# Decoder layer: attention, selective state-space scan and table-coded gated feed-forward

A Trainium2 kernel in raw Bass, and a series of changes to it. Each change is traced through the code, then its result is given.

The first stage runs four blocks `b` of sixteen state groups `n`, each of four units `et`: ACT prepares scaled inputs and decays, PE transposes each unit's scaled inputs, DVE scans, Pool applies the C rows and each finished group is stored or summed into DRAM by DMA. Between the units, tables such as `ATT_AT`, `PROJ_AT` and `RES_AT` place the attention of chunk `b` and the preparation of the next block at fixed `(n, et)` steps. The buffer `x_sb` holds one chunk, which SP loads, DVE's `residual` updates, ACT normalizes with Pool's `rstd` and `shift`, and SP stores. The second stage gates and normalizes the rows and decodes the feed-forward weights through a sixteen-entry table. Each engine issues its own stream in program order, and counting semaphores order the engines, the PSUM banks and the ring slots.

## The inputs

The reference program's inputs, by name, type and shape:

~~~text
x: float32 [4, 512, 512]
ctx_1024: float32 [4, 512, 256]
L0_attn_weight_qkv: float32 [768, 512]
L0_attn_weight_proj: float32 [512, 512]
L0_xattn_in_proj_w: float32 [512, 256]
L0_xattn_conv_w: float32 [512, 4]
L0_xattn_conv_b: float32 [512]
L0_xattn_x_proj_w: float32 [48, 512]
L0_xattn_dt_proj_w: float32 [512, 16]
L0_xattn_dt_proj_b: float32 [512]
L0_xattn_A_log: float32 [512, 16]
L0_xattn_D: float32 [512]
L0_ffn_lut: float32 [16]
L0_ffn_gate_idx: int32 [1376, 512]
L0_ffn_up_idx: int32 [1376, 512]
L0_ffn_down_idx: int32 [512, 1376]
~~~

## The kernel

This version passes the check below. Parts that the changes do not touch are left out, as marked.

~~~python
import concourse.bass as bass
from concourse import mybir
from contextlib import ExitStack
S, L, H = 4, 512, 512
QT, HD = 4, 32
DM, DI, DS, DR, TAPS = 256, 512, 16, 16, 4
P = 128
LQ = L // S
ET = DI // P
HT = H // P
CR = 4
DR_RING = 8
SR = 3
GR = 4
NB = 4
F = 1376
FT = -(-F // P)
FLAST = F - (FT - 1) * P
EPS = 1e-5
MASKED = -1e30
def decoder_kernel(nc, xT, x, ctxT, wqkvT, wpT, ipT, chan, xpT, dtT, lut, idx, ident_c, headsum_c, spread_c,
                   pick_c, out):
    f32, bf16, i32 = mybir.dt.float32, mybir.dt.bfloat16, mybir.dt.int32
    ALU, ACT, AX = mybir.AluOpType, mybir.ActivationFunctionType, mybir.AxisListType
    x1_scratch = nc.dram_tensor("x1_scratch", [S, L, H], f32, kind="Internal").ap()
    y_scratch = nc.dram_tensor("y_scratch", [S, DI, L], f32, kind="Internal").ap()
    y2_scratch = nc.dram_tensor("y2_scratch", [S, DI, L], f32, kind="Internal").ap()
    c_scratch = nc.dram_tensor("c_scratch", [S, DS, L], f32, kind="Internal").ap()
    x2_scratch = nc.dram_tensor("x2_scratch", [S, L, H], f32, kind="Internal").ap()
    wd_scratch = nc.dram_tensor("wd_scratch", [FT, P, H], f32, kind="Internal").ap()
    top = ExitStack()
    with top:
        def sem(name, ctx=top):
            return ctx.enter_context(nc.semaphore(name))
        ident = top.enter_context(nc.sbuf_tensor("ident", [P, P], f32))
        banks = top.enter_context(nc.psum_tensor("banks", [P, 8, 512], f32))
        stats = top.enter_context(nc.sbuf_tensor("stats", [P, 4, 6], f32))
        meanvar = top.enter_context(nc.sbuf_tensor("meanvar", [P, 4, 2], f32))
        vareps = top.enter_context(nc.sbuf_tensor("vareps", [P, 4], f32))
        rstd = top.enter_context(nc.sbuf_tensor("rstd", [P, 4], f32))
        shift = top.enter_context(nc.sbuf_tensor("shift", [P, 4], f32))
        minus_half = top.enter_context(nc.sbuf_tensor("minus_half", [P, 4], f32))
# ... lines 43 to 45 left out
def layer(nc, top, ident, banks, ln, xT, x, ctxT, wqkvT, wpT, ipT, chan, xpT, dtT, ident_c, x1_scratch,
          y_scratch, y2_scratch, c_scratch, lut, idx, x2_scratch, wd_scratch, out):
    f32, f32r, i32 = mybir.dt.float32, mybir.dt.float32r, mybir.dt.int32
    ALU, ACT, AX = mybir.AluOpType, mybir.ActivationFunctionType, mybir.AxisListType
    stats, meanvar, vareps, rstd, shift, minus_half = ln
    def sem(name):
        return top.enter_context(nc.semaphore(name))
    NH = 4 * QT
    scan_buffers, row_buffers, ffn_buffers = ExitStack(), ExitStack(), ExitStack()
    with scan_buffers as ctx:
        def sb(name, shape, dt=f32):
            return ctx.enter_context(nc.sbuf_tensor(name, shape, dt))
# ... lines 58 to 80 left out
        BT = sb("BT", [P, 2, S, DS])
# ... lines 82 to 87 left out
    ROW = HT * L
    with row_buffers as ctx:
        ctx.enter_context(nc.sbuf_tensor("rows_at", [P, 40 + 2 * ROW], f32))
        rows_in = ctx.enter_context(nc.sbuf_tensor("rows_in", [P, S - 1, 2 * ROW], f32))
    with ffn_buffers as ctx:
        def sb(name, shape, dt=f32):
            return ctx.enter_context(nc.sbuf_tensor(name, shape, dt))
# ... lines 95 to 111 left out
        skip_d = lambda et: ch[:, et, TAPS + 2:TAPS + 3]
        a_log = ch[:, :, TAPS + 3:TAPS + 3 + DS]
        (ip_in, ch_in, ident_in, wqkv_in, wp_in, w_in, ctx_in, xT_in, x_in, negA_ready, setup_done, mask_ready, half_ready,
         inproj_out, xp_ready, tap_ready, u_ready, xproj_out, bc_ready, bt_out, bt_ready, dt_out, abs_ready, expneg_ready, log_ready,
         rounded_ready, rest_ready, base_ready, delta_ready, uT_out,
         uT_ready, deltaT_out, duT_ready, scaled_ready, decay_ready, dbu_out, scan_ready, hc_ready, skip_ready, y_init,
         odd_first, kv_out, kv_ready, q_out, prod_ready, score_ready, max_ready, sub_ready, exp_ready, sum_ready,
         inv_ready, prob_ready, pv_step, att_out, attT_ready, proj_out, res_ready, stat_ready, mv_ready, ve_ready,
         rstd_ready, mean_rstd_ready, shift_ready, x1_ready, c_stored, x1_out, y_out) = [sem(n) for n in (
             "ip_in ch_in ident_in wqkv_in wp_in w_in ctx_in xT_in x_in negA_ready setup_done mask_ready half_ready "
             "inproj_out xp_ready tap_ready u_ready xproj_out bc_ready bt_out bt_ready dt_out abs_ready expneg_ready log_ready rounded_ready rest_ready base_ready delta_ready uT_out "
             "uT_ready deltaT_out duT_ready scaled_ready decay_ready dbu_out scan_ready hc_ready skip_ready y_init "
             "odd_first kv_out kv_ready q_out prod_ready score_ready max_ready sub_ready exp_ready sum_ready "
             "inv_ready prob_ready pv_step att_out attT_ready proj_out res_ready stat_ready mv_ready ve_ready "
             "rstd_ready mean_rstd_ready shift_ready x1_ready c_stored x1_out y_out").split()]
        added = [sem(f"added{r}") for r in range(GR)]
        crep_in = [sem(f"crep_in{r}") for r in range(CR)]
        UN = DS * ET
        UNITS = S * UN
        N_W = 3
        DOWN = (3, 2, 1)
        N_ROW = len(DOWN)
        nth = lambda s: S - 1 - s
        PV = [(i, j) for i in DOWN for j in range(i + 1)]
        N_PV = len(PV)
        pv_done = lambda i: sum(k + 1 for k in DOWN if k >= i)
        DT_JOBS = lambda m: [(kind, m, e + d) for e in (0, 2) for kind in ("dt", "expneg") for d in (0, 1)]
        RAMP_JOBS = ([("in", 0, et) for et in range(ET)] + [("kv", 0, 0), ("xp", 0, 0), ("kv", 0, 1), ("kv", 0, 2)] + DT_JOBS(0)
                     + [("bt", 0, 0), ("kv", 0, 3)] + [("uT", 0, lc) for lc in range(S)] + [("q", 0, 3)]
                     + [("dT", 0, lc) for lc in range(S)] + [("q", 0, 2), ("q", 0, 1)])
        NEXT_AT = {(0, 0): ("in", 0), (0, 1): ("in", 1), (0, 2): ("in", 2), (0, 3): ("in", 3),
                   (4, 2): ("kv", 0), (4, 3): ("kv", 1), (6, 0): ("kv", 2), (6, 1): ("kv", 3),
                   (7, 1): ("uT", 2), (7, 2): ("uT", 3), (8, 0): ("dt", 0), (8, 1): ("dt", 1),
                   (10, 0): ("dt", 2), (10, 1): ("dt", 3), (12, 0): ("q", 3), (12, 1): ("q", 2), (12, 2): ("q", 1),
                   (12, 3): ("dT", 0), (13, 0): ("dT", 1), (13, 1): ("dT", 2), (13, 2): ("dT", 3)}
        ALSO_AT = {(4, 1): ("xp", 0), (6, 1): ("bt", 0), (7, 0): ("uT", 0)}
        THEN_AT = {(7, 0): ("uT", 1)}
        ATT_ORDER = (3, 0, 2, 1)
        ATT_AT = {(3, 0): 3, (3, 1): 0, (4, 1): 2, (6, 0): 1}
        LAST_ATT_AT = {(3, 0): 3, (3, 1): 0, (4, 0): 2, (5, 0): 1}
        att_nth = ATT_ORDER.index
        PROJ_AT = {(14, 1): 3, (14, 2): 2, (14, 3): 1, (15, 0): 0}
        LAST_PROJ_AT = {(5, 1): 3, (5, 3): 2, (6, 1): 1, (6, 3): 0}
        def jobs_of(b, n, et):
            out = []
            att_at = ATT_AT if b + 1 < S else LAST_ATT_AT
            if (n, et) in att_at:
                out.append(("att", b, att_at[n, et]))
            if b + 1 < S:
                for table in (ALSO_AT, NEXT_AT, THEN_AT):
                    if (n, et) in table:
                        kind, i = table[n, et]
                        out.append((kind, b + 1, i))
                        if kind == "dt" and i % 2:
                            out += [("expneg", b + 1, i - 1), ("expneg", b + 1, i)]
            proj_at = PROJ_AT if b + 1 < S else LAST_PROJ_AT
            if (n, et) in proj_at:
                out.append(("proj", b, proj_at[n, et]))
            return out
        ORDERED = RAMP_JOBS + [job for b in range(S) for n in range(DS) for et in range(ET) for job in jobs_of(b, n, et)]
        N_RAMP = len(RAMP_JOBS)
        BANK = [at % 8 if at < N_RAMP else NB + at % (8 - NB) for at in range(len(ORDERED))]
        bank_of = lambda job: BANK[ORDERED.index(job)]
        def group_sum(g):
            if g % DS == 1:
                return odd_first, 16 * (g // DS) + 16
            return added[g % GR], 16 * sum(i % DS != 1 for i in range(g % GR, g + 1, GR))
        y_rows = y_scratch.rearrange("b (p t) l -> p b (t l)", p=P)
        y2_rows = y2_scratch.rearrange("b (p t) l -> p b (t l)", p=P)
        group = lambda g: state[:, g % GR].rearrange("p t l -> p (t l)")
        def freed(job):
            kind, m, i = job
            return {"in": (tap_ready, (TAPS - 1) * (ET * m + i + 1)),
                    "kv": (kv_ready, S * m + i + 1), "q": (prod_ready, N_ROW * m + nth(i) + 1),
                    "xp": (bc_ready, m + 1), "bt": (bt_ready, m + 1), "dt": (base_ready, ET * m + i + 1),
                    "expneg": (delta_ready, ET * m + i + 1), "uT": (uT_ready, S * m + i + 1),
                    "dT": (duT_ready, S * m + i + 1), "att": (attT_ready, S * m + att_nth(i) + 1),
                    "proj": (res_ready, S * m + nth(i) + 1)}[kind]
        def bank_freed(job):
            at = ORDERED.index(job)
            before = [ORDERED[i] for i in range(at) if BANK[i] == BANK[at]]
            return freed(before[-1]) if before else ()
        def ramp_freed(bank):
            return freed([ORDERED[i] for i in range(N_RAMP) if BANK[i] == bank][-1])
# ... lines 196 to 201 left out
        WD, HG, HTILE = FT * H, 512, FT * P
# ... lines 203 to 227 left out
        TT = S * L // P
        GT = 4
        TB = S * L // 512
        RR = 4
        LEAF_ROLE = [0, 1, 2, 3, 1, 3, 2, 4]
        MUX = [(0, 1, 1), (2, 3, 1), (0, 2, 2), (1, 3, 1), (2, 4, 1), (1, 2, 2), (0, 1, 3)]
        MUX_LEAVES = [2, 4, 4, 6, 7, 7, 7]
        MUX_AFTER = {2: 2, 5: 5, 6: 6}
        LEAF_AFTER = {4: 1, 5: 2, 6: 3}
        LEAF_AFTER_LAST = {1: 5, 2: 4, 3: 6}
        ROLES = [(None, 0, 1, 3, 2), (None, 2, 3, 1, 0)]
        def buffer(role, c, parity):
            return leaf[:, ROLES[parity][role], :] if role else w32[:, c, :]
        NORMS = [(0, range(S)), (1, range(S)), (2, range(S)), (3, (0, 1)), (3, (2, 3))]
        def sum_bank(b, lt):
            return (4, 0, 4)[b] + lt if b < 3 else 6 + lt % 2
        ORDER = [("split", 4), ("split", 5), ("norm", 0), ("norm", 1), ("split", 6), ("norm", 2), ("norm", 3),
# ... lines 245 to 248 left out
        with nc.Block() as block:
            @block.sync
            def _(sp):
                def load_ctx(m):
                    if m:
                        sp.wait_ge(inproj_out, ET * m)
                    sp.dma_start(ctx_sb[:], ctxT.rearrange("(t p) (b l) -> p t b l", p=P, b=S)[:, :, m, :])\
                        .then_inc(ctx_in, 16)
                def load_xT(c):
                    if c:
                        sp.wait_ge(q_out, N_ROW * c)
                        sp.wait_ge(kv_out, S * c)
                    for t in range(HT):
                        source = xT.rearrange("(t p) (s c l) -> t p s c l", p=P, s=S, c=S)[t, :, :, c, :]
                        sp.dma_start(xT_sb[:, t], source).then_inc(xT_in, 16)
                def load_x(c):
                    if c:
                        sp.wait_ge(x1_out, 16 * c)
                    sp.dma_start(x_sb[:], x.rearrange("s (c p) h -> p s c h", p=P)[:, :, c, :]).then_inc(x_in, 16)
                def store_c(m):
                    sp.wait_ge(bc_ready, m + 1)
                    sp.dma_start(c_scratch[m], c_rows).then_inc(c_stored, 16)
# ... lines 271 to 278 left out
                def store_x1(c):
                    sp.wait_ge(x1_ready, S * c + S)
                    sp.dma_start(x1_scratch.rearrange("s (c p) h -> p s c h", p=P)[:, :, c, :], x_sb[:])\
                        .then_inc(x1_out, 16)
                def store_skip(m):
                    sp.wait_ge(skip_ready, ET * m + ET)
                    sp.dma_start(y_rows[:, m], u[:].rearrange("p t l -> p (t l)")).then_inc(y_init, 16)
                def store_first_odd(m):
                    sp.wait_ge(hc_ready, UN * m + 2 * ET)
                    sp.dma_start(y2_rows[:, m], group(DS * m + 1)).then_inc(odd_first, 16)
                def load_idx(f, c):
                    sp.dma_start(idx_sb[:, c, :], idx[f, :, c * H:(c + 1) * H]).then_inc(idx_in[c], 16)
                def next_idx(f, c):
                    sp.wait_ge(mux_ready, f * 21 + 7 * c + 7)
                    load_idx(f + 1, c)
                def store_x2(b):
                    sp.wait_ge(x2_ready, b * 4 + 4)
                    sp.dma_start(x2_scratch[b].rearrange("(t p) h -> p t h", p=P), x1b[b]).then_inc(x2_out[b], 16)
                def store_wd(f):
                    sp.wait_ge(mux_ready, f * 21 + 21)
                    sp.dma_start(wd_scratch[f], w32[:, 2, :]).then_inc(wd_stored, 16)
                def load_row(b):
                    sp.wait_ge(y_out, 16 * b + 16)
                    sp.dma_start(x1b[b], x1_scratch[b].rearrange("(t p) h -> p t h", p=P)).then_inc(x1_in[b], 16)
                    sp.dma_start(yb[b], y_scratch[b].rearrange("(p t) l -> p t l", p=P)).then_inc(y_in[b], 16)
                sp.dma_start(ip[:], ipT.rearrange("(t p) n -> p t n", p=P)).then_inc(ip_in, 16)
                load_ctx(0)
                load_xT(0)
                sp.dma_start(wqkv[:], wqkvT.rearrange("(t p) n -> p t n", p=P)).then_inc(wqkv_in, 16)
                load_ctx(1)
                sp.dma_start(wp[:], wpT.rearrange("(t p) n -> p t n", p=P)).then_inc(wp_in, 16)
                load_x(0)
                store_c(0)
                for g in range(CR - 1):
                    repeat_c(g)
                store_skip(0)
                for b in range(S):
                    for n in range(DS):
                        g = DS * b + n + CR - 1
                        if n == 0 and b == 0:
                            load_xT(1)
                        if n == 3 and b:
                            store_x1(b - 1)
                        if n == 2 and b + 2 < S:
                            load_ctx(b + 2)
                        if n == 5 and b:
                            load_x(b)
                        if n == 6 and b + 1 < S:
                            store_c(b + 1)
                        if n == 13 and b + 2 < S:
                            load_xT(b + 2)
                        if n == 13 and b + 1 < S:
                            store_skip(b + 1)
                        if g < DS * S:
                            repeat_c(g)
                        if n == 2:
                            store_first_odd(b)
                        if b == S - 1 and n == 10:
                            store_x1(b)
                        if b == S - 1 and n == 12:
                            sp.wait_ge(x1_out, 16 * S)
                            sp.dma_start(table[:], lut.to_broadcast([P, 16])).then_inc(lut_in, 16)
                            load_idx(0, 0)
                        if b == S - 1 and n >= 12 and n - 12 < S - 1:
                            load_row(n - 12)
                load_idx(0, 1)
                load_idx(0, 2)
                store_x2(0)
                next_idx(0, 0)
                load_row(S - 1)
                store_x2(1)
                next_idx(0, 1)
                store_x2(2)
                next_idx(0, 2)
                store_wd(0)
                store_x2(3)
                with sp.Fori(1, FT - 1) as f:
                    for c in range(3):
                        next_idx(f, c)
                    store_wd(f)
                store_wd(FT - 1)
                sp.wait_ge(wd_stored, 16 * FT)
                sp.wait_ge(wlo_ready, 2 * FT)
                for f in range(FT):
# ... lines 363 to 380 left out
            def _(pe):
# ... lines 382 to 397 left out
                def project_q(c, s, bank):
                    for t in range(HT):
                        last = mm(banks[:, bank, :], xT_sb[:, t, s, :], wqkv[:, t, 0:QT * P],
                                  start=t == 0, stop=t == HT - 1)
                    last.then_inc(q_out, 1)
# ... lines 403 to 409 left out
                def b_transposed(m, bank):
                    pe.wait_ge(bc_ready, m + 1)
                    for lc in range(S):
                        last = nc.tensor.transpose(banks[:, bank, lc * DS:(lc + 1) * DS],
                                                   b_rows[:, lc * LQ:(lc + 1) * LQ], ident[0:DS, 0:DS])
                    last.then_inc(bt_out, 1)
                def delta_mm(m, et, bank):
                    pe.wait_ge(bc_ready, m + 1)
                    mm(banks[:, bank, :], dt_w[2 * DS:3 * DS + 1, et * P:(et + 1) * P], dt_ones, start=True, stop=True)\
                        .then_inc(dt_out, 1)
                def u_transposed(m, lc, bank):
                    pe.wait_ge(u_ready, ET * m + ET)
                    for et in range(ET):
                        last = nc.tensor.transpose(banks[:, bank, et * P:(et + 1) * P],
                                                   u[:, et, lc * LQ:(lc + 1) * LQ], ident[:])
                    last.then_inc(uT_out, 1)
# ... lines 426 to 451 left out
                def do_job(job):
# ... lines 453 to 458 left out
                    if kind == "in":
                        in_proj(m, i, bank)
                    elif kind == "kv":
                        project_kv(m, i, bank)
                    elif kind == "q":
                        project_q(m, i, bank)
                    elif kind == "xp":
                        x_proj(m, bank)
                    elif kind == "bt":
                        b_transposed(m, bank)
                    elif kind == "dt":
                        delta_mm(m, i, bank)
                    elif kind == "uT":
                        u_transposed(m, i, bank)
                    elif kind == "dT":
                        delta_transposed(m, i, bank)
                    elif kind == "att":
                        attention_transposed(m, i, bank)
                    else:
# ... lines 478 to 573 left out
            def _(act):
                A = nc.scalar.activation
# ... lines 576 to 612 left out
                def keep_bt(m):
                    act.wait_ge(bt_out, m + 1)
                    A(BT[:, m % 2].rearrange("p c n -> p (c n)"), banks[:, bank_of(("bt", m, 0)), 0:S * DS], ACT.Copy)\
                        .then_inc(bt_ready, 1)
# ... lines 617 to 638 left out
                def skip_term(m):
                    act.wait_ge(xproj_out, m + 1)
                    act.wait_ge(uT_out, S * m + S)
                    for et in range(ET):
                        A(u[:, et, :], u[:, et, :], ACT.Copy, scale=skip_d(et)).then_inc(skip_ready, 1)
                def exp_scores(c):
                    act.wait_ge(sub_ready, c + 1)
                    A(prob[:], prob[:], ACT.Exp, scale=float(HD) ** -0.5).then_inc(exp_ready, 1)
                def keep_attT(c, s):
                    if s == S - 1 and c:
                        act.wait_ge(proj_out, S * c)
                    act.wait_ge(att_out, S * c + att_nth(s) + 1)
                    if s:
                        A(attT[:, s].rearrange("p t l -> p (t l)"), banks[:, bank_of(("att", c, s)), :], ACT.Copy)\
                            .then_inc(attT_ready, 1)
                    else:
                        A(attT[:, 0, 0, :], banks[:, bank_of(("att", c, s)), 0:LQ], ACT.Copy).then_inc(attT_ready, 1)
                def normalized(c):
                    act.wait_ge(shift_ready, c + 1)
                    for s in range(S):
                        A(x_sb[:, s, :], x_sb[:, s, :], ACT.Identity, bias=shift[:, s:s + 1], scale=rstd[:, s:s + 1])\
                            .then_inc(x1_ready, 1)
                def scale_input(g):
                    m, n = divmod(g, DS)
                    if n == 0:
                        act.wait_ge(duT_ready, S * m + S)
                        act.wait_ge(bt_ready, m + 1)
                    if g >= SR:
                        act.wait_ge(dbu_out, ET * (g - SR) + ET)
                    for lc in range(S):
                        A(scaled[:, g % SR, lc, :], duT[m % 2][:, lc, :], ACT.Copy, scale=BT[:, m % 2, lc, n:n + 1])\
                            .then_inc(scaled_ready, 1)
                def decays(g):
                    m, n = divmod(g, DS)
                    for et in range(ET):
                        k = ET * g + et
                        if n == 0:
                            act.wait_ge(delta_ready, ET * m + et + 1)
                        if k >= DR_RING:
                            act.wait_ge(scan_ready, k - DR_RING + 1)
                        A(decay[:, k % DR_RING, :], delta[m % 2][:, et, :], ACT.Exp, scale=negA[:, et, n:n + 1])\
                            .then_inc(decay_ready, 1)
                for et in range(ET):
                    keep_in(0, et)
                silu_u(0)
                keep_kv(0, 0)
                keep_bc(0)
                keep_kv(0, 1)
                keep_kv(0, 2)
                softplus_parts(0, (0, 1))
                softplus_parts(0, (2, 3))
                keep_bt(0)
                keep_kv(0, 3)
                keep_uT(0)
                scale_input(0)
                decays(0)
                scale_input(1)
                decays(1)
                exp_scores(0)
                skip_term(0)
                for b in range(S):
                    more = b + 1 < S
                    m = c = b + 1
                    for n in range(DS):
                        g = DS * b + n + 2
                        if g < DS * S:
                            scale_input(g)
                            decays(g)
                        if n == 0 and b:
                            normalized(b - 1)
                        if n == 2:
                            keep_attT(b, 3)
                            keep_attT(b, 0)
                        elif n == (4 if more else 3):
                            keep_attT(b, 2)
                        elif n == (5 if more else 4):
                            keep_attT(b, 1)
                        if n == 8 and not more:
                            normalized(b)
                        if more:
                            if n == 0:
                                for et in range(ET):
                                    keep_in(m, et)
                            elif n == 2:
                                silu_u(m)
                            elif n == 4:
                                keep_bc(m)
                                keep_kv(c, 0)
                                keep_kv(c, 1)
                            elif n == 5:
                                keep_kv(c, 2)
                                keep_kv(c, 3)
                                keep_bt(m)
                            elif n == 6:
                                keep_uT(m)
                            elif n == 7:
                                softplus_parts(m, (0, 1))
                            elif n == 9:
                                softplus_parts(m, (2, 3))
                            elif n == 10:
                                skip_term(m)
                            elif n == 13:
                                exp_scores(c)
                def gates(b):
                    act.wait_ge(x1_in[b], 16)
                    act.wait_ge(*((res_ready, S * S), (scan_ready, UNITS), (x2lo_ready, 4), (dbu_out, UNITS))[b])
                    if b < 3:
                        for t in range(4):
                            A(banks[:, sum_bank(b, t), :], x1b[b][:, t, :], ACT.Silu).then_inc(gate_ready, 1)
                    else:
                        A(last_gate, x1b[b], ACT.Silu).then_inc(gate_ready, 1)
                def norm_apply(i):
                    b, lts = NORMS[i]
                    act.wait_ge(shift2_ready, i + 1)
                    for lt in lts:
                        A(x1b[b][:, lt, :], banks[:, sum_bank(b, lt), :], ACT.Identity, bias=shift[:, lt:lt + 1],
                          scale=rstd[:, lt:lt + 1]).then_inc(x2_ready, 1)
                def x2T_hi(b):
                    if b:
                        act.wait_ge(x2_out[b - 1], 16)
                    for ht in range(HT):
                        act.wait_ge(x2T_out, b * 4 + ht + 1)
                        A(x2T[:, b, 0, ht, :], banks[:, sum_bank(b, ht), :], ACT.Copy).then_inc(x2hi_ready, 1)
                def leaves(f, c, par, js=range(7), first=False):
                    n7 = f * 21 + 7 * c
                    parity = (par + c) % 2
                    act.wait_ge(bits_ready, f * 9 + 3 * c + 1)
                    for j in js:
                        if j == 0:
                            if not first:
                                if c < 2:
                                    act.wait_ge(wlo_ready, f * 2 + c - 1)
                                else:
                                    act.wait_ge(wd_stored, f * 16)
                        elif j in LEAF_AFTER:
                            act.wait_ge(mux_ready, n7 + LEAF_AFTER[j])
                        elif not (first and c == 0):
                            act.wait_ge(mux_ready, n7 - 7 + LEAF_AFTER_LAST[j])
                        A(buffer(LEAF_ROLE[j], c, parity), bit0[:, parity, :], ACT.Identity,
                          bias=table[:, 2 * j:2 * j + 1], scale=table_gap[:, j:j + 1]).then_inc(leaf_ready, 1)
                        if j == 3 and c:
                            act.wait_ge(mux_ready, n7)
# ... lines 781 to 783 left out
                def silus(f, tb):
                    act.wait_ge(gate_up_out, f * 4 + tb + 1)
                    if not isinstance(f, int) or f or tb >= 2:
                        act.wait_ge(h_ready, f * 4 + tb - 1)
                    A(silu[:, tb % 2, :], banks[:, 2 * tb, :], ACT.Silu).then_inc(silu_ready, 1)
# ... lines 789 to 817 left out
                def tile(f, par):
                    for c in range(3):
                        leaves(f + 1, c, par)
                        silus(f, c)
                    silus(f, 3)
# ... lines 823 to 846 left out
            def _(dve):
                V = nc.vector
# ... lines 849 to 878 left out
                def row_maximum(c):
                    dve.wait_ge(score_ready, N_ROW * c + N_ROW)
                    V.tensor_reduce(rowmax[:], score[:].rearrange("p i j h -> p i h j"), AX.X, ALU.max)\
                        .then_inc(max_ready, 1)
# ... lines 883 to 979 left out
                def norm_shift(i):
                    cols = slice(NORMS[i][1][0], NORMS[i][1][-1] + 1)
                    dve.wait_ge(rstd2_ready, i + 1)
                    V.scalar_tensor_tensor(shift[:, cols], meanvar[:, cols, 0], -1.0, rstd[:, cols],
                                           ALU.mult, ALU.mult).then_inc(shift2_ready, 1)
                def x2T_lo(b):
                    for ht in range(HT):
                        dve.wait_ge(x2hi_ready, b * 4 + ht + 1)
                        V.tensor_tensor(x2T[:, b, 1, ht, :], banks[:, sum_bank(b, ht), :],
                                        x2T[:, b, 0, ht, :].bitcast(f32), ALU.subtract).then_inc(x2lo_ready, 1)
                def inner(f, tb):
                    dve.wait_ge(silu_ready, f * 4 + tb + 1)
                    V.tensor_tensor(hT[:, f, tb * 512:(tb + 1) * 512], silu[:, tb % 2, :],
                                    banks[:, 2 * tb + 1, :], ALU.mult).then_inc(h_ready, 1)
                V.memset(score[:], MASKED).then_inc(mask_ready, 1)
                dve.wait_ge(mask_ready, 1)
                V.memset(score[:, 0, 0, :], 0.0).then_inc(setup_done, 1)
                V.memset(bc_dt[2 * DS:4 * DS, :], 1.0).then_inc(setup_done, 1)
                dve.wait_ge(ch_in, 16)
                for et in range(ET):
                    earlier_taps(0, et)
                dve.wait_ge(negA_ready, 1)
                V.tensor_scalar(negA[:], negA[:], -1.0, None, ALU.mult).then_inc(setup_done, 1)
                dve.wait_ge(setup_done, 3)
                softplus(0, (0, 1))
                softplus(0, (2, 3))
                head_products(0, 3)
                head_sums(0, 3)
                for lc in range(S):
                    du_product(0, lc)
                head_products(0, 2)
                head_sums(0, 2)
                head_products(0, 1)
                head_sums(0, 1)
                row_maximum(0)
                QK_AT = {(11, 2): 3, (11, 3): 2, (12, 1): 1}
                SUMS_AT = {(11, 3): 3, (12, 0): 2, (12, 2): 1}
                DU_AT = {(12, 3): 0, (13, 0): 1, (13, 1): 2, (13, 2): 3}
                RES_AT = {(14, 1): 3, (14, 2): 2, (15, 0): 1, (15, 1): 0}
                LAST_RES_AT = {(5, 2): 3, (6, 0): 2, (6, 2): 1, (7, 0): 0}
                for b in range(S):
                    more = b + 1 < S
                    m = c = b + 1
                    for n in range(DS):
                        for et in range(ET):
                            at = (n, et)
                            scan(UN * b + ET * n + et)
                            if b == 0 and at == (0, 1):
                                row_inverse(0)
                            if more:
                                if n == 1:
                                    earlier_taps(m, et)
                                if at in QK_AT:
                                    head_products(c, QK_AT[at])
                                if at in SUMS_AT:
                                    head_sums(c, SUMS_AT[at])
                                if at in ((9, 0), (11, 0)):
                                    softplus(m, (0, 1) if n == 9 else (2, 3))
                                if at in DU_AT:
                                    du_product(m, DU_AT[at])
                                if at == (12, 3):
                                    row_maximum(c)
                                if at == (14, 2):
                                    row_inverse(c)
                            res_at = RES_AT if more else LAST_RES_AT
                            if at in res_at:
                                residual(b, res_at[at])
                            if not more and at == (15, 1):
                                gate_y(0)
                norm_stats(0)
                gate_y(1)
                dve.wait_ge(lut_in, 16)
                pairs = table[:].rearrange("p (j two) -> p j two", two=2)
                V.tensor_tensor(table_gap[:], pairs[:, :, 1], pairs[:, :, 0], ALU.subtract).then_inc(gap_ready, 1)
                for k in range(3):
                    take_bit(k, 0, 0, 0)
                norm_shift(0)
                select(0, 0, 0)
# ... lines 1058 to 1080 left out
                def tile(f, par, last=False):
                    for c in range(3):
                        select(f + 1, c, par, last=last and c == 2)
                        inner(f, c)
                    inner(f, 3)
# ... lines 1086 to 1120 left out
            def _(pool):
                G = nc.gpsimd
                def softmax_difference(c):
                    pool.wait_ge(max_ready, c + 1)
                    if c:
                        pool.wait_ge(pv_step, N_PV * c)
                    G.tensor_tensor(prob[:], score[:], rowmax[:].unsqueeze(2).to_broadcast([P, S, S, NH]),
                                    ALU.subtract).then_inc(sub_ready, 1)
                def softmax_quotient(c):
                    pool.wait_ge(inv_ready, c + 1)
                    G.tensor_tensor(prob[:], prob[:], rowinv[:].unsqueeze(2).to_broadcast([P, S, S, NH]), ALU.mult)\
                        .then_inc(prob_ready, 1)
                def weighted_values(c, at):
                    i, j = PV[at]
                    buf = prod_a if i in (3, 1) else prod_b
                    if at == 0:
                        pool.wait_ge(prob_ready, c + 1)
                    if i < 2 and j == 0:
# ... lines 1139 to 1160 left out
                def add_odd_sum(b):
                    pool.wait_ge(*group_sum(DS * b + DS - 2))
                    pool.wait_ge(*group_sum(DS * b + DS - 1))
                    pool.dma_start(y_rows[:, b], y2_rows[:, b], accum_op=ALU.add, max_dma_last_dim=4 * ET * L)\
                        .then_inc(y_out, 16)
                def norm_factors(c):
                    pool.wait_ge(mv_ready, S * c + S)
                    G.tensor_scalar(vareps[:], meanvar[:, :, 1], EPS, None, ALU.add).then_inc(ve_ready, 1)
                    pool.wait_ge(ve_ready, c + 1)
                    if c:
                        pool.wait_ge(x1_ready, S * c)
                    G.tensor_tensor(rstd[:], vareps[:], minus_half[:], ALU.pow).then_inc(rstd_ready, 1)
                    pool.wait_ge(rstd_ready, c + 1)
                    G.tensor_tensor(shift[:], meanvar[:, :, 0], rstd[:], ALU.mult).then_inc(mean_rstd_ready, 1)
                    pool.wait_ge(mean_rstd_ready, c + 1)
                    G.tensor_scalar(shift[:], shift[:], -1.0, None, ALU.mult).then_inc(shift_ready, 1)
                G.memset(minus_half[:], -0.5).then_inc(half_ready, 1)
                pool.wait_ge(half_ready, 1)
                softmax_difference(0)
                for b in range(S):
                    more = b + 1 < S
                    c = b + 1
                    for n in range(DS):
                        for et in range(ET):
                            at = (n, et)
                            k = UN * b + ET * n + et
                            output_product(k)
                            if et == 1 and k >= ET:
                                add_group(k // ET - 1)
                            if k == 2:
                                softmax_quotient(0)
                            w = k - 3 if b == 0 else k - UN * b
                            if 0 <= w < 7:
                                weighted_values(b, w)
                            if at in ((2, 3), (3, 0)):
                                weighted_values(b, 7 + n - 2)
                            if b and at == (4, 0):
                                add_odd_sum(b - 1)
                            if more:
                                if at == (12, 3):
                                    softmax_difference(c)
                                elif at == (14, 2):
                                    softmax_quotient(c)
                            if at == ((15, 2) if more else (7, 1)):
                                norm_factors(b)
                def stage2_rstd(i):
                    b, lts = NORMS[i]
                    cols = slice(lts[0], lts[-1] + 1)
                    pool.wait_ge(ve2_ready, i + 1)
                    pool.wait_ge(*((x2_ready, 4 * b + lts[0]) if i else (x1_ready, S * S)))
                    G.tensor_tensor(rstd[:, cols], vareps[:, cols], minus_half[:, cols], ALU.pow)\
                        .then_inc(rstd2_ready, 1)
                def gate_y(b):
                    pool.wait_ge(gate_ready, 4 * b + 1)
                    pool.wait_ge(y_in[b], 16)
                    G.tensor_tensor(yb[b], yb[b], last_gate, ALU.mult).then_inc(gated, 1)
                def top_and_leaf7(f, c, par):
                    parity = (par + c) % 2
                    pool.wait_ge(idx_in[c], f * 16 + 16)
                    if not (isinstance(f, int) and f == 0 and c == 0):
                        pool.wait_ge(mux_ready, f * 21 + 7 * c)
                    G.tensor_tensor(pool_wait_here[:, 0:1], minus_half[:, 0:1], minus_half[:, 0:1], ALU.add)
                    G.tensor_scalar(bits[:, 2, :], idx_sb[:, c, :], 8, None, ALU.is_ge).then_inc(top_ready, 1)
                    pool.wait_ge(bits_ready, f * 9 + 3 * c + 1)
                    G.tensor_tensor(pool_wait_here[:, 1:2], minus_half[:, 0:1], minus_half[:, 0:1], ALU.add)
                    G.tensor_scalar(buffer(4, c, parity), bit0[:, parity, :], table_gap[:, 7:8], table[:, 14:15],
                                    ALU.mult, ALU.add).then_inc(leaf7_ready, 1)
                def low_part(f, c, par):
                    if c:
                        pool.wait_ge(whi_ready, f * 2 + c)
                        G.tensor_tensor(wgu[:, par, c - 1, 1, :], w32[:, c - 1, :],
                                        wgu[:, par, c - 1, 0, :].bitcast(f32), ALU.subtract).then_inc(wlo_ready, 1)
                add_group(DS * S - 1)
                stage2_rstd(0)
                pool.wait_ge(gap_ready, 1)
                top_and_leaf7(0, 0, 0)
                top_and_leaf7(0, 1, 0)
                add_odd_sum(S - 1)
                stage2_rstd(1)
                low_part(0, 1, 0)
                top_and_leaf7(0, 2, 0)
                low_part(0, 2, 0)
# ... lines 1243 to 1251 left out
                def tile(f, par):
                    for c in range(3):
                        top_and_leaf7(f, c, par)
                        low_part(f, c, par)
# ... lines 1256 to 1267 left out
def kernel(**inputs):
# ... lines 1269 to 1272 left out
    def arr(name):
        return np.asarray(inputs[name])
# ... lines 1275 to 1281 left out
    def tiles(w):
        return np.concatenate([w, w[:FT * P - F]], axis=0).reshape(FT, P, H)
# ... lines 1284 to 1294 left out
    pick = np.tile(np.eye(32), (3, 1)).astype(ml_dtypes.bfloat16)
# ... lines 1296 to 1314 left out
    for name, a in arrays.items():
        a = arrays[name] = np.ascontiguousarray(a)
        args[name] = nc.dram_tensor(f"in_{name}", a.shape, mybir.dt.from_np(a.dtype), kind="ExternalInput").ap()
    out = nc.dram_tensor("out_0", (S, L, H), mybir.dt.float32, kind="ExternalOutput").ap()
# ... lines 1319 to 1322 left out
~~~

## The check

Each version is built for the chip and then run in the instruction-level simulator with its race detector on. The run must end, and the outputs must be finite and agree with the reference within bounds. A version can fail by a data race (a PSUM bank conflict among them), a semaphore race, a deadlock, NaN or inf, wrong values, a read of memory that it has not written, or a refusal by the build. The simulator fills memory that was never written with NaN and refuses most reads of bytes that still belong to an earlier tile.

## Change 1, to the kernel above

~~~diff
--- before.py
+++ after.py
@@ -1201,7 +1201,7 @@
                                     softmax_difference(c)
                                 elif at == (14, 2):
                                     softmax_quotient(c)
-                            if at == ((15, 2) if more else (7, 1)):
+                            if at == ((15, 0) if more else (7, 0)):
                                 norm_factors(b)
                 def stage2_rstd(i):
                     b, lts = NORMS[i]
~~~

Pool calls `norm_factors(b)` at (15, 0) instead of (15, 2), and at (7, 0) instead of (7, 1) in the last block. Two things are to be checked: whether DVE's residuals can bring `mv_ready` to `S * c + S` while Pool waits there with its later `output_product` calls unissued, and whether `rstd` and `shift` are overwritten only after the previous chunk's `normalized` has read them.

`norm_factors` waits `mv_ready` >= `S * c + S`, and the last residual it needs, row 0, stands at (15, 1) in `RES_AT` and at (7, 0) in `LAST_RES_AT`. When Pool stops at (15, 0) it has issued the block's products through unit 60, and DVE must still scan unit 61 before `residual(b, 0)`. Units 60 to 63 share group 15, whose slot `g % GR` was group 11's, and Pool called `add_group` for group 11 at (12, 1). The withheld products, units 61 to 63, consume group 15's scans and release none of them. In the last block the residual follows scan (7, 0); group 7's slot was group 3's, handed to `add_group` at (4, 1). The count arrives in both cases.

Before writing `rstd`, Pool waits `x1_ready` >= `S * c`. Each `normalized` call adds `S` = 4, so this covers chunks 0 to c - 1. `shift` is written after the `rstd_ready` wait, behind the same guard. `normalized(b - 1)`, at ACT's n == 0, needs only the `shift_ready` of the previous block's call. Both buffers are free when overwritten.

Verdict: it passes the check.

Result: the version passed the check.

## Change 2, on top of change 1

~~~diff
--- before.py
+++ after.py
@@ -147,11 +147,11 @@
         ALSO_AT = {(4, 1): ("xp", 0), (6, 1): ("bt", 0), (7, 0): ("uT", 0)}
         THEN_AT = {(7, 0): ("uT", 1)}
         ATT_ORDER = (3, 0, 2, 1)
-        ATT_AT = {(3, 0): 3, (3, 1): 0, (4, 1): 2, (6, 0): 1}
-        LAST_ATT_AT = {(3, 0): 3, (3, 1): 0, (4, 0): 2, (5, 0): 1}
+        ATT_AT = {(2, 0): 3, (2, 1): 0, (4, 1): 2, (6, 0): 1}
+        LAST_ATT_AT = {(2, 1): 3, (2, 2): 0, (3, 2): 2, (4, 3): 1}
         att_nth = ATT_ORDER.index
         PROJ_AT = {(14, 1): 3, (14, 2): 2, (14, 3): 1, (15, 0): 0}
-        LAST_PROJ_AT = {(5, 1): 3, (5, 3): 2, (6, 1): 1, (6, 3): 0}
+        LAST_PROJ_AT = {(5, 0): 3, (5, 2): 2, (6, 0): 1, (6, 2): 0}
         def jobs_of(b, n, et):
             out = []
             att_at = ATT_AT if b + 1 < S else LAST_ATT_AT
@@ -317,11 +317,11 @@
                         g = DS * b + n + CR - 1
                         if n == 0 and b == 0:
                             load_xT(1)
-                        if n == 3 and b:
+                        if n == 2 and b:
                             store_x1(b - 1)
                         if n == 2 and b + 2 < S:
                             load_ctx(b + 2)
-                        if n == 5 and b:
+                        if n == 4 and b:
                             load_x(b)
                         if n == 6 and b + 1 < S:
                             store_c(b + 1)
@@ -739,6 +739,8 @@
                                 skip_term(m)
                             elif n == 13:
                                 exp_scores(c)
+                            elif n == 15:
+                                normalized(b)
                 def gates(b):
                     act.wait_ge(x1_in[b], 16)
                     act.wait_ge(*((res_ready, S * S), (scan_ready, UNITS), (x2lo_ready, 4), (dbu_out, UNITS))[b])
@@ -1015,8 +1017,8 @@
                 QK_AT = {(11, 2): 3, (11, 3): 2, (12, 1): 1}
                 SUMS_AT = {(11, 3): 3, (12, 0): 2, (12, 2): 1}
                 DU_AT = {(12, 3): 0, (13, 0): 1, (13, 1): 2, (13, 2): 3}
-                RES_AT = {(14, 1): 3, (14, 2): 2, (15, 0): 1, (15, 1): 0}
-                LAST_RES_AT = {(5, 2): 3, (6, 0): 2, (6, 2): 1, (7, 0): 0}
+                RES_AT = {(13, 3): 3, (14, 0): 2, (14, 1): 1, (14, 3): 0}
+                LAST_RES_AT = {(5, 1): 3, (5, 3): 2, (6, 1): 1, (6, 3): 0}
                 for b in range(S):
                     more = b + 1 < S
                     m = c = b + 1
~~~

Attention, last-block projection, residual, `store_x1` and `load_x` steps move earlier, and ACT gains a `normalized(b)` call at n == 15. Two things are to be checked: whether each chunk of `x_sb` is normalized exactly once, with `x1_ready` rising by `S` per chunk, and whether PE can reach each projection while DVE waits in the earlier `residual` with its later scans unissued.

ACT's loop keeps `if n == 0 and b:` with `normalized(b - 1)` and gains `normalized(b)` at n == 15 while `more`. Chunks 0, 1 and 2 are thus normalized twice. For chunk 0 the first pass writes `x_sb` in place at the end of block 0. Block 1 issues `scale_input(18)` and `decays(18)`, then the second pass reads `x_sb[:, 0, :]`. `normalized` waits only `shift_ready` >= 1, long true. The waits between cover unit transposes through group 15 and scans through group 16, fed by activations issued before the first pass. Nothing that ACT waits for reports that pass, so the read races its write.

A chip would be harmed too: scale and shift apply twice. The doubled `x1_ready` also lets `store_x1(0)` pass mid-rewrite, but that store stands behind `repeat_c(20)`, which reuses group 16's C slot and needs Pool's products of scans that already release the second pass.

DVE waits at (13, 3), unit 55. Units have four banks, so PE's unit 57, at (14, 1), reuses unit 53's scanned bank. That place holds; the first is a race.

Verdict: it fails with a data race.

Result: the version failed with a data race.

~~~text
RaceCondition: Single-core race (core 0)
READ(x_sb) without proper synchronization with prior op WRITE(x_sb) which is Activation instruction #225, but this READ is only synchronized with Activation instructions through #216.
Prior Instruction I-3895 : ACT Activation wait:S[shift_ready]>=1 out=[dt.float32@x_sb_set:[[2048, 128], [1, 512]]] in=[dt.float32@x_sb_set:[[2048, 128], [1, 512]], dt.float32@shift_set:[[4, 128], [1, 1]], dt.float32@rstd_set:[[4, 128], [1, 1]], 0] func=ActivationFunctionType.Identity  update:S[x1_ready]++1
Current Instruction I-3913 : ACT Activation wait:S[shift_ready]>=1 out=[dt.float32@x_sb_set:[[2048, 128], [1, 512]]] in=[dt.float32@x_sb_set:[[2048, 128], [1, 512]], dt.float32@shift_set:[[4, 128], [1, 1]], dt.float32@rstd_set:[[4, 128], [1, 1]], 0] func=ActivationFunctionType.Identity  update:S[x1_ready]++1
~~~

## Change 3, to the kernel above

This one passes the check and is taken as given; a later change starts from it.

~~~diff
--- before.py
+++ after.py
@@ -147,11 +147,11 @@
         ALSO_AT = {(4, 1): ("xp", 0), (6, 1): ("bt", 0), (7, 0): ("uT", 0)}
         THEN_AT = {(7, 0): ("uT", 1)}
         ATT_ORDER = (3, 0, 2, 1)
-        ATT_AT = {(3, 0): 3, (3, 1): 0, (4, 1): 2, (6, 0): 1}
-        LAST_ATT_AT = {(3, 0): 3, (3, 1): 0, (4, 0): 2, (5, 0): 1}
+        ATT_AT = {(2, 0): 3, (2, 1): 0, (4, 1): 2, (6, 0): 1}
+        LAST_ATT_AT = {(2, 1): 3, (2, 2): 0, (3, 2): 2, (4, 3): 1}
         att_nth = ATT_ORDER.index
         PROJ_AT = {(14, 1): 3, (14, 2): 2, (14, 3): 1, (15, 0): 0}
-        LAST_PROJ_AT = {(5, 1): 3, (5, 3): 2, (6, 1): 1, (6, 3): 0}
+        LAST_PROJ_AT = {(5, 0): 3, (5, 2): 2, (6, 0): 1, (6, 2): 0}
         def jobs_of(b, n, et):
             out = []
             att_at = ATT_AT if b + 1 < S else LAST_ATT_AT
~~~

## Change 4, to the kernel above

~~~diff
--- before.py
+++ after.py
@@ -321,7 +321,7 @@
                             store_x1(b - 1)
                         if n == 2 and b + 2 < S:
                             load_ctx(b + 2)
-                        if n == 5 and b:
+                        if n == 4 and b:
                             load_x(b)
                         if n == 6 and b + 1 < S:
                             store_c(b + 1)
~~~

SP issues `load_x(b)` at n == 4 instead of n == 5. Two things are to be checked: whether the `x1_out` wait still keeps the load from overwriting `x_sb` before `store_x1(b - 1)` has read it, and whether that wait can be met while SP holds back the `repeat_c(g)` calls that follow it.

`store_x1(b - 1)` at n == 3 reads `x_sb` and adds 16 to `x1_out`; `load_x(b)` waits `x1_out` >= `16 * c` with c = b. There is one store per chunk, and `load_x(b - 1)` waited for all earlier ones, so no two stores share the count in flight. The Trainium skill (DMA: Bandwidth & Descriptors) states that the full increment means the transfer has landed, hence `x_sb` has been read. The store itself waited `x1_ready` >= 4 * b, so ACT had finished all four rows of chunk b - 1. The load still cannot overwrite unread data at n == 4.

At n == 3 SP issues the store and then `repeat_c(g)` for group 16 * b + 6. At n == 4 the load stands before `repeat_c(g)` for group 16 * b + 7. The `x1_ready` wait was passed in SP's own stream before the store was issued, so `x1_out` depends on the DMA engines alone. No scan, product or activation must run for it, and the held `repeat_c` calls follow once the store completes. No circle can form.

Verdict: it passes the check.

Result: the version passed the check.

## Change 5, on top of change 3

~~~diff
--- before.py
+++ after.py
@@ -317,11 +317,11 @@
                         g = DS * b + n + CR - 1
                         if n == 0 and b == 0:
                             load_xT(1)
-                        if n == 3 and b:
+                        if n == 2 and b:
                             store_x1(b - 1)
                         if n == 2 and b + 2 < S:
                             load_ctx(b + 2)
-                        if n == 5 and b:
+                        if n == 4 and b:
                             load_x(b)
                         if n == 6 and b + 1 < S:
                             store_c(b + 1)
@@ -704,14 +704,12 @@
                         if g < DS * S:
                             scale_input(g)
                             decays(g)
-                        if n == 0 and b:
-                            normalized(b - 1)
-                        if n == 2:
+                        if n == 1:
                             keep_attT(b, 3)
                             keep_attT(b, 0)
-                        elif n == (4 if more else 3):
+                        elif n == (4 if more else 2):
                             keep_attT(b, 2)
-                        elif n == (5 if more else 4):
+                        elif n == (5 if more else 3):
                             keep_attT(b, 1)
                         if n == 8 and not more:
                             normalized(b)
@@ -739,6 +737,8 @@
                                 skip_term(m)
                             elif n == 13:
                                 exp_scores(c)
+                            elif n == 15:
+                                normalized(b)
                 def gates(b):
                     act.wait_ge(x1_in[b], 16)
                     act.wait_ge(*((res_ready, S * S), (scan_ready, UNITS), (x2lo_ready, 4), (dbu_out, UNITS))[b])
@@ -1015,8 +1015,8 @@
                 QK_AT = {(11, 2): 3, (11, 3): 2, (12, 1): 1}
                 SUMS_AT = {(11, 3): 3, (12, 0): 2, (12, 2): 1}
                 DU_AT = {(12, 3): 0, (13, 0): 1, (13, 1): 2, (13, 2): 3}
-                RES_AT = {(14, 1): 3, (14, 2): 2, (15, 0): 1, (15, 1): 0}
-                LAST_RES_AT = {(5, 2): 3, (6, 0): 2, (6, 2): 1, (7, 0): 0}
+                RES_AT = {(13, 3): 3, (14, 0): 2, (14, 1): 1, (14, 3): 0}
+                LAST_RES_AT = {(5, 1): 3, (5, 3): 2, (6, 1): 1, (6, 3): 0}
                 for b in range(S):
                     more = b + 1 < S
                     m = c = b + 1
@@ -1201,7 +1201,7 @@
                                     softmax_difference(c)
                                 elif at == (14, 2):
                                     softmax_quotient(c)
-                            if at == ((15, 2) if more else (7, 1)):
+                            if at == ((15, 0) if more else (7, 0)):
                                 norm_factors(b)
                 def stage2_rstd(i):
                     b, lts = NORMS[i]
~~~

ACT's `keep_attT` calls, DVE's residuals, Pool's `norm_factors` and SP's `store_x1` and `load_x` move earlier, and `normalized` moves from the next block's n == 0 to n == 15. Two things are to be checked: whether PE can reach the projection at (14, 1) while DVE waits in `residual` at (13, 3), and whether `normalized(b)` at n == 15 can get `shift_ready` without later ACT work.

DVE stops in `residual(b, 3)` at (13, 3) with unit 55 scanned; its projection is PE's at (14, 1), unit 57. Jobs after the ramp use banks `NB + at % (8 - NB)`, 4 to 7, leaving four for units, and unit 57 reuses unit 53's. ACT scales group 14 at n == 12, where `decays` needs scans through group 12. The four projections take the banks of the four `dT` jobs, the last freed by `DU_AT` at (13, 2). The residuals at (14, 0), (14, 1) and (14, 3) lead their projections by 2, 2 and 1 units. In the last block each projection stands one step before its residual. PE reaches every one. While ACT waits in `keep_attT` at n == 1, and in the last block also at n == 2 and n == 3, it has scaled groups 3, 4 and 5 of the block, one past the groups of the transposes awaited there.

`normalized(b)` waits `shift_ready` >= b + 1, from Pool's `norm_factors(b)` at (15, 0). That needs the residuals, ending at (14, 3), and `x1_ready` >= 4 * b, from n == 15 one block earlier. Group 15's scaled inputs and decays, and `exp_scores(c)` for Pool's `softmax_quotient(c)`, come from ACT's n == 13. Nothing later on ACT is needed. Chunks 0 to 2 are normalized once here and chunk 3 at n == 8.

Verdict: it passes the check.

Result: the version passed the check.

## Change 6, on top of change 4

~~~diff
--- before.py
+++ after.py
@@ -704,14 +704,12 @@
                         if g < DS * S:
                             scale_input(g)
                             decays(g)
-                        if n == 0 and b:
-                            normalized(b - 1)
-                        if n == 2:
+                        if n == 1:
                             keep_attT(b, 3)
                             keep_attT(b, 0)
-                        elif n == (4 if more else 3):
+                        elif n == (4 if more else 2):
                             keep_attT(b, 2)
-                        elif n == (5 if more else 4):
+                        elif n == (5 if more else 3):
                             keep_attT(b, 1)
                         if n == 8 and not more:
                             normalized(b)
@@ -1015,8 +1013,8 @@
                 QK_AT = {(11, 2): 3, (11, 3): 2, (12, 1): 1}
                 SUMS_AT = {(11, 3): 3, (12, 0): 2, (12, 2): 1}
                 DU_AT = {(12, 3): 0, (13, 0): 1, (13, 1): 2, (13, 2): 3}
-                RES_AT = {(14, 1): 3, (14, 2): 2, (15, 0): 1, (15, 1): 0}
-                LAST_RES_AT = {(5, 2): 3, (6, 0): 2, (6, 2): 1, (7, 0): 0}
+                RES_AT = {(13, 3): 3, (14, 0): 2, (14, 1): 1, (14, 3): 0}
+                LAST_RES_AT = {(5, 1): 3, (5, 3): 2, (6, 1): 1, (6, 3): 0}
                 for b in range(S):
                     more = b + 1 < S
                     m = c = b + 1
~~~

ACT's `keep_attT` calls and DVE's residuals move to earlier steps, and ACT's `normalized(b - 1)` call at n == 0 is removed. Two things are to be checked: whether PE can reach the transposes at (3, 0) and (3, 1) while ACT waits for `att_out` at n == 1, and whether `x1_ready` reaches every count awaited by `store_x1` and `norm_factors`.

ACT reaches n == 1's `keep_attT` after `scale_input` and `decays` for group 3 of the block, since `g = DS * b + n + 2`. The transposes at (3, 0) and (3, 1) belong to units of that group, so PE has their scaled inputs. In blocks 0 to 2 their banks come from `("in", b + 1, 0)` and `("in", b + 1, 1)`, freed by DVE at (1, 0) and (1, 1) after ACT's `keep_in` at n == 0. PE gets there.

`normalized` raises `x1_ready` by 4 per call, and the one call left is at n == 8 under `not more`, for chunk 3. In block 1 at n == 3, SP's `store_x1(0)` waits `x1_ready` >= 4 at count 0. `normalized(3)` needs `shift_ready` >= 4, so Pool must pass `norm_factors(1)`, which waits `x1_ready` >= 4. The circle is closed.

Engines stop sooner. `repeat_c(22)` is held behind SP's wait, so Pool stops at group 22 before its et == 1 call of `add_group(21)`. Group 25 needs group 21's slot, scans end at 100, and ACT's `decays(27)` wants 108 - 8 + 1.

Verdict: it deadlocks.

Result: the version deadlocked.

~~~text
DeadlockException: Deadlock detected!
simulate(): machine quiescent with 19 timeline(s) still parked — deadlock:
  core 0 I-134: parked on SemWait { wait: SyncWait { sync_type: semaphore, id: 163, ant_name: Some("x1_ready"), wait_mode: sem_ge_imm, wait_value: Some(4), wait_reg: None }, receive_overhead_ns: 0 }
  core 0 I-1412: parked on DeviceAcquire { device: Engine { engine: PE, component: WAIT_STAGE }, role: OTHER, parts: DeviceParts { mask: 65535, mode: 0 } }
  core 0 I-1412: parked on SemWait { wait: SyncWait { sync_type: semaphore, id: 136, ant_name: Some("scan_ready"), wait_mode: sem_ge_imm, wait_value: Some(101), wait_reg: None }, receive_overhead_ns: 29 }
  core 0 I-1413: parked on DeviceAcquire { device: Engine { engine: PE, component: WAIT_STAGE }, role: OTHER, parts: DeviceParts { mask: 65535, mode: 0 } }
[cut]
~~~

## Change 7, on top of change 5

~~~diff
--- before.py
+++ after.py
@@ -147,11 +147,11 @@
         ALSO_AT = {(4, 1): ("xp", 0), (6, 1): ("bt", 0), (7, 0): ("uT", 0)}
         THEN_AT = {(7, 0): ("uT", 1)}
         ATT_ORDER = (3, 0, 2, 1)
-        ATT_AT = {(2, 0): 3, (2, 1): 0, (4, 1): 2, (6, 0): 1}
-        LAST_ATT_AT = {(2, 1): 3, (2, 2): 0, (3, 2): 2, (4, 3): 1}
+        ATT_AT = {(3, 0): 3, (3, 1): 0, (4, 1): 2, (6, 0): 1}
+        LAST_ATT_AT = {(3, 0): 3, (3, 1): 0, (4, 0): 2, (5, 0): 1}
         att_nth = ATT_ORDER.index
         PROJ_AT = {(14, 1): 3, (14, 2): 2, (14, 3): 1, (15, 0): 0}
-        LAST_PROJ_AT = {(5, 0): 3, (5, 2): 2, (6, 0): 1, (6, 2): 0}
+        LAST_PROJ_AT = {(5, 1): 3, (5, 3): 2, (6, 1): 1, (6, 3): 0}
         def jobs_of(b, n, et):
             out = []
             att_at = ATT_AT if b + 1 < S else LAST_ATT_AT
@@ -317,7 +317,7 @@
                         g = DS * b + n + CR - 1
                         if n == 0 and b == 0:
                             load_xT(1)
-                        if n == 2 and b:
+                        if n == 3 and b:
                             store_x1(b - 1)
                         if n == 2 and b + 2 < S:
                             load_ctx(b + 2)
~~~

PE's attention transposes and last-block projections return to their later steps, and SP's `store_x1` returns to n == 3, while the other engines keep their schedule. Two things are to be checked: whether PE has the `scaled_ready` counts it needs to reach each transpose while ACT waits in the earlier `keep_attT`, and whether each last-block projection can complete while DVE waits in `residual` at the same step.

When ACT waits in `keep_attT` at n == 1, `g = DS * b + n + 2` has taken it through `scale_input` of group 3, and `scaled_ready` reaches 4 * (16 * b + 4). The transposes at (3, 0) and (3, 1) are steps of group 3. In blocks 0 to 2, rows 2 and 1 are awaited at n == 4 and n == 5, with groups 6 and 7 scaled, for (4, 1) and (6, 0). In the last block n == 2 gives group 4 for (4, 0) and n == 3 gives group 5 for (5, 0), exactly enough. Every transpose has its counts.

`residual(b, 3)` at (5, 1) follows scan (5, 1), so PE has transposed that unit's scaled inputs, and the projection of the same step needs no later unit. The last block's jobs are 140 to 147: rows 3, 0, 2, 1 in banks 4 to 7, then projections 3, 2, 1, 0 in the same banks. `freed` asks `attT_ready` of 13 to 16, supplied by ACT at n == 1, 2 and 3. The last waits only for the transpose at (5, 0). The pairs at (5, 3), (6, 1) and (6, 3) use the same counts, so each projection completes.

Verdict: it passes the check.

Result: the version passed the check.
